# A change to a kernel

A Trainium2 kernel in Tile for eight cores. Each change is traced through the code before it is run; then its result is given, and at the end why.

## The reference

~~~python
import numpy as np
import jax
import jax.numpy as jnp
def _softmax(x, axis=-1):
    return jax.nn.softmax(x, axis=axis)
def _gelu(x):
    return jax.nn.gelu(x, approximate=True)
def _silu(x):
    return jax.nn.silu(x)
def _sigmoid(x):
    return jax.nn.sigmoid(x)
def _layernorm(x, axis=-1, eps=1e-5):
    m = jnp.mean(x, axis=axis, keepdims=True)
    v = jnp.var(x, axis=axis, keepdims=True)
    return (x - m) / jnp.sqrt(v + eps)
def _scatter_add(tgt, idx, src, axis=0):
    return tgt.at[idx].add(src)
def _segment_sum(src, seg, n):
    return jax.ops.segment_sum(src, seg, n)
kernel_name = 'mk_conv_preact_d1_conv_nchw64_8447ec'
def setup_float32(seed: int = 0):
    np.random.seed(seed)
    _w = jnp.asarray
    def _rec_inputs():
        import jax
        import jax.numpy as jnp
        _gk = jax.random.key(0)
        x = -0.0009438 + 1 * jax.random.normal(jax.random.fold_in(_gk, 1), (2, 64, 96, 96), jnp.float32)
        return x
    x = _rec_inputs()
    def _L0_conv_setup():
        import jax, jax.numpy as jnp
        import numpy as np
        C = 64
        def conv1x1(x, w, b):
            return jnp.einsum('bchw,oc->bohw', x, w) + b[None, :, None, None]
        key = jax.random.key(0)
        ks = jax.random.split(key, 7)
        B, H, W = (2, 96, 96)
        s = 1.0 / np.sqrt(C)
        return {'frame': jax.random.normal(ks[0], (B, C, H, W), dtype=jnp.float32), 'theta_w': jax.random.uniform(ks[1], (C, C), jnp.float32, -s, s), 'theta_b': jax.random.uniform(ks[2], (C,), jnp.float32, -s, s), 'phi_w': jax.random.uniform(ks[3], (C, C), jnp.float32, -s, s), 'phi_b': jax.random.uniform(ks[4], (C,), jnp.float32, -s, s), 'W_w': jax.random.uniform(ks[5], (C, C), jnp.float32, -s, s), 'W_b': jax.random.uniform(ks[6], (C,), jnp.float32, -s, s)}
    _L0_conv_all = _L0_conv_setup()
    _L0_conv_in = {k: v for k, v in _L0_conv_all.items() if k in ('theta_w', 'theta_b', 'phi_w', 'phi_b', 'W_w', 'W_b', )}
    del _L0_conv_all
    return {
        "x": x,
        "L0_conv_theta_w": _L0_conv_in["theta_w"],
        "L0_conv_theta_b": _L0_conv_in["theta_b"],
        "L0_conv_phi_w": _L0_conv_in["phi_w"],
        "L0_conv_phi_b": _L0_conv_in["phi_b"],
        "L0_conv_W_w": _L0_conv_in["W_w"],
        "L0_conv_W_b": _L0_conv_in["W_b"],
    }
def reference_float32(x, L0_conv_theta_w, L0_conv_theta_b, L0_conv_phi_w, L0_conv_phi_b, L0_conv_W_w, L0_conv_W_b):
    import jax
    import jax.numpy as jnp
    def _L0_conv_ref(frame, theta_w, theta_b, phi_w, phi_b, W_w, W_b):
        import jax, jax.numpy as jnp
        import numpy as np
        C = 64
        def conv1x1(x, w, b):
            return jnp.einsum('bchw,oc->bohw', x, w) + b[None, :, None, None]
        B, Cc, H, Wd = frame.shape
        N = H * Wd
        x = conv1x1(frame, theta_w, theta_b).reshape(B, Cc, N).transpose(0, 2, 1)
        y = conv1x1(frame, phi_w, phi_b).reshape(B, Cc, N)
        scores = jnp.einsum('bnc,bcm->bnm', x, y)
        attn = jax.nn.softmax(scores, axis=1)
        z = jnp.einsum('bnm,bnc->bmc', attn.transpose(0, 2, 1).transpose(0, 2, 1), x)
        z = jnp.einsum('bnm,bmc->bnc', attn, x)
        z = z.transpose(0, 2, 1).reshape(B, Cc, H, Wd)
        return conv1x1(z, W_w, W_b)
    def _gn(v, G=32, eps=1e-5):
        B_, C_, H_, W_ = v.shape
        g = v.reshape(B_, G, C_ // G, H_, W_)
        m = jnp.mean(g, axis=(2, 3, 4), keepdims=True)
        s = jnp.var(g, axis=(2, 3, 4), keepdims=True)
        return ((g - m) / jnp.sqrt(s + eps)).reshape(v.shape)
    def _ln_c(v, eps=1e-6):
        m = jnp.mean(v, axis=1, keepdims=True)
        s = jnp.var(v, axis=1, keepdims=True)
        return (v - m) / jnp.sqrt(s + eps)
    def _ln_t(v, eps=1e-5):
        m = jnp.mean(v, axis=-1, keepdims=True)
        s = jnp.var(v, axis=-1, keepdims=True)
        return (v - m) / jnp.sqrt(s + eps)
    def _to_tokens(v):
        B_, C_, H_, W_ = v.shape
        return v.reshape(B_, C_, H_ * W_).transpose(0, 2, 1)
    def _from_tokens(t, like):
        B_, C_, H_, W_ = like.shape
        return t.transpose(0, 2, 1).reshape(B_, C_, H_, W_)
    x = x + _L0_conv_ref(_gn(x), L0_conv_theta_w, L0_conv_theta_b, L0_conv_phi_w, L0_conv_phi_b, L0_conv_W_w, L0_conv_W_b)
    return x
_drawn_inputs = setup_float32
def setup_float32(seed=0):
    import zlib
    import numpy as np
    out = dict(_drawn_inputs(seed))
    spreads = {}
    factors = {}
    for name, (base, spread) in spreads.items():
        noise = np.random.default_rng([zlib.crc32(name.encode()), seed]).standard_normal(out[name].shape)
        drawn = base * np.exp(spread * noise) if base else spread * noise
        out[name] = jnp.asarray(drawn.astype(out[name].dtype))
    for name, factor in factors.items():
        out[name] = (out[name] * factor).astype(out[name].dtype)
    return out
def setup_inputs():
    return {k: jnp.asarray(v).astype(jnp.bfloat16) for k, v in setup_float32(0).items()}
def reference(**inputs):
    out = reference_float32(**{k: v.astype(jnp.float32) for k, v in inputs.items()})
    return jax.tree.map(lambda v: v.astype(jnp.bfloat16), out)
~~~

## The kernel

This version passes the check below.

~~~python
from concourse import bass, mybir
from concourse.libnrt import (
    PhysicalAddress,
    get_dma_mask_from_physical,
    logical_to_physical_core_id,
)
FP32 = mybir.dt.float32
BF16 = mybir.dt.bfloat16
I32 = mybir.dt.int32
ACT = mybir.ActivationFunctionType
ALU = mybir.AluOpType
AX = mybir.AxisListType
PE = mybir.EngineType.PE
ACTE = mybir.EngineType.Activation
DVE = mybir.EngineType.DVE
POOL = mybir.EngineType.Pool
SP = mybir.EngineType.SP
NB = 2
C = 64
N = 9216
HN = N // 2
NQ = N // 8
HQ = NQ // 2
STAGES = [(0, 4 * k, 4) for k in range(9)] + [(1, 4 * k, 4) for k in range(3)] + [
    (1, 12 + 2 * k, 2) for k in range(11)] + [(1, 34, 1), (1, 35, 1)]
EPS = 1e-5
LIMIT = 1e30
ALAG = 8
NE = 7
PIECES = [[(0, 0, 512, 0, 0, 0), (0, 512, 512, 1, 0, 1), (0, 1024, 128, 2, 0, 0), (1, 0, 128, 2, 128, 0)],
          [(1, 128, 512, 0, 0, 1), (1, 640, 512, 1, 0, 0)]]
SPAN = [(0, 1280), (1280, 2304)]
PIECES3 = [[(0, 0, 512, 0, 0, 0), (0, 512, 512, 1, 0, 1), (0, 1024, 128, 2, 0, 0)],
           [(1, 0, 512, 0, 0, 1), (1, 512, 512, 1, 0, 0)],
           [(1, 1024, 128, 0, 0, 0)]]
SPAN3 = [(0, 1152), (1152, 2176), (2176, 2304)]
def input_shard_spec():
    return {}
def kernel(tc, ins, outs):
    nc = tc.nc
    x = ins["x"]
    tw, tb = ins["L0_conv_theta_w"], ins["L0_conv_theta_b"]
    pw, pb = ins["L0_conv_phi_w"], ins["L0_conv_phi_b"]
    ww, wb = ins["L0_conv_W_w"], ins["L0_conv_W_b"]
    out = outs[0]
    xf = x.rearrange("b c h w -> b c (h w)")
    of = out.rearrange("b c h w -> b c (h w)")
    groups8 = [list(range(8))]
    with tc.sbuf_pool(name="const", bufs=1) as cp, \
         tc.sbuf_pool(name="small", bufs=3) as sp, \
         tc.sbuf_pool(name="ebuf", bufs=1) as ep, \
         tc.psum_pool(name="ps", bufs=1) as pp:
        def ctile(shape, dt, name):
            return cp.tile(shape, dt, name=name)
        xq = [ctile([128, HQ], BF16, f"xq{b}") for b in range(NB)]
        xd = [ctile([128, NQ], BF16, f"xd{b}") for b in range(NB)]
        xr = [ctile([128, HN], BF16, f"xr{b}") for b in range(NB)]
        wts = ctile([C, 3, C], BF16, "wts")
        bia = ctile([C, 2], BF16, "bia")
        wbb = ctile([128, 1], BF16, "wbb")
        def load_q(b):
            nc.sync.dma_start(out=xq[b][:],
                              in_=xf[b, :, bass.ds(no[0], NQ)].rearrange("c (h f) -> h c f", h=2))
        def load_d(b):
            for h in range(2):
                nc.sync.dma_start(out=xd[b][h * C:(h + 1) * C, :], in_=xf[b, :, bass.ds(no[0], NQ)])
        def load_r(b, lo, hi):
            nc.sync.dma_start(out=xr[b][:, lo:hi], in_=xf[b].rearrange("c (h f) -> h c f", h=2)[:, :, lo:hi])
        ri = ctile([128, 128], I32, "ri")
        ci = ctile([128, 128], I32, "ci")
        rj = ctile([128, 128], I32, "rj")
        cj = ctile([128, 128], I32, "cj")
        eq = ctile([128, 128], FP32, "eq")
        gmat = ctile([128, 128], BF16, "gmat")
        cmat = ctile([128, 128], BF16, "cmat")
        bmask = ctile([128, 128], FP32, "bmask")
        idd = ctile([C, 2, C], BF16, "idd")
        half = ctile([128, 1], FP32, "half")
        ceps = ctile([128, 3], FP32, "ceps")
        tbb = ctile([128, 128], BF16, "tbb")
        wT4 = ctile([128, 4, C], BF16, "wT4")
        SB = [pp.tile([128, 3, 512], FP32, name="SA"), pp.tile([128, 2, 512], FP32, name="SB")]
        ZB = [pp.tile([128, 512], FP32, name=f"Z{p}") for p in range(2)]
        Z = [z[:, 0:HQ // 2] for z in ZB]
        U = pp.tile([128, 512], FP32, name="U")
        V = U
        d_ = [dict() for _ in range(NB)]
        def stats_local(b):
            st = ctile([128, 2, 6], FP32, f"st{b}")
            for k in range(2):
                nc.vector.bn_stats(out=st[:, k, :], in_=xq[b][:, k * (HQ // 2):(k + 1) * (HQ // 2)])
            al = ctile([128, 8, 12], FP32, f"stall{b}")
            with tc.collective(replica_groups=groups8, shared_outs=[al[:]], sems=1) as cc:
                inc = cc.remote_dma_broadcast_einops(al[:], st[:].rearrange("p a b -> p (a b)"),
                                                     remote_sem=cc.sems[0], repeat="R p f -> S p R f")
                cc.wait_inc(cc.sems[0], inc, acquire=[al[:]])
            d_[b]["stall"] = al
        def stats_a(b):
            d = d_[b]
            mv = ctile([128, 2], FP32, f"mv{b}")
            hl = ctile([128, 2, 2], BF16, f"hl{b}")
            nc.vector.bn_aggr(out=mv[:], in_=d["stall"][:].rearrange("p a b -> p (a b)"))
            nc.vector.scalar_tensor_tensor(out=mv[:, 1:2], in0=mv[:, 0:1], scalar=mv[:, 0:1],
                                           in1=mv[:, 1:2], op0=ALU.mult, op1=ALU.add)
            nc.vector.tensor_copy(out=hl[:, 0, :], in_=mv[:])
            nc.vector.tensor_sub(hl[:, 1, :], mv[:], hl[:, 0, :])
            d["hl"] = hl
        def stats_b(b, ps):
            hl = d_[b]["hl"]
            for k in range(2):
                nc.tensor.matmul(ps[:, 0:2], lhsT=gmat[:], rhs=hl[:, k, :], start=(k == 0), stop=(k == 1))
            for k in range(2):
                nc.tensor.matmul(ps[:, 2:3], lhsT=cmat[:], rhs=hl[:, k, 0:1], start=(k == 0), stop=(k == 1))
        def stats_c(b, ps):
            gs = ctile([128, 3], FP32, f"gs{b}")
            nc.vector.tensor_tensor(out=gs[:], in0=ps[:, 0:3], in1=ceps[:], op=ALU.add)
            var = ctile([128, 1], FP32, f"var{b}")
            nc.vector.scalar_tensor_tensor(out=var[:], in0=gs[:, 0:1], scalar=gs[:, 0:1], in1=gs[:, 1:2],
                                           op0=ALU.mult, op1=ALU.subtract)
            nc.vector.tensor_scalar(out=var[:], in0=var[:], scalar1=-EPS, scalar2=-1.0, op0=ALU.min, op1=ALU.mult)
            rstd = ctile([128, 1], FP32, f"rstd{b}")
            nc.gpsimd.tensor_tensor(out=rstd[:], in0=var[:], in1=half[:], op=ALU.pow)
            d_[b].update(gs=gs, rstd=rstd, xc=ctile([128, NQ], BF16, f"xc{b}"),
                         u=ctile([128, 2, HN], BF16, f"u{b}"))
        def norm_m(b, lo, hi, eng):
            sl = xr[b][:, lo:hi]
            eng.tensor_scalar(out=sl, in0=sl, scalar1=d_[b]["gs"][:, 0:1], scalar2=d_[b]["rstd"][:],
                              op0=ALU.subtract, op1=ALU.mult)
        def norm_n(b, lo, hi, eng):
            eng.tensor_scalar(out=d_[b]["xc"][:, lo:hi], in0=xd[b][:, lo:hi], scalar1=d_[b]["gs"][:, 2:3],
                              scalar2=d_[b]["rstd"][:], op0=ALU.subtract, op1=ALU.mult)
        def u_both(b, lo, hi, ps):
            d = d_[b]
            w = hi - lo
            for k in range(2):
                nc.tensor.matmul(ps[:, k * w:(k + 1) * w], lhsT=mt0[:, k, :], rhs=xr[b][:, lo:hi],
                                 start=True, stop=True)
            nc.vector.tensor_scalar(out=d["u"][:, :, lo:hi], in0=ps[:, 0:2 * w].rearrange("p (k w) -> p k w", k=2),
                                    scalar1=cst[:], scalar2=None, op0=ALU.add)
        def u_mm(G, ps):
            b, k = divmod(G, 9)
            nc.tensor.matmul(ps[:], lhsT=mt0[:, 0, :], rhs=xr[b][:, k * 512:(k + 1) * 512], start=True, stop=True)
        def u_out(G, ps):
            b, k = divmod(G, 9)
            u = d_[b]["u"]
            sl = slice(k * 512, (k + 1) * 512)
            nc.vector.tensor_scalar(out=u[:, 0, sl], in0=ps[:], scalar1=cst[:], scalar2=None, op0=ALU.add)
            for h in range(2):
                nc.sync.dma_start(out=u[(1 - h) * C:(2 - h) * C, 1, sl], in_=u[h * C:(h + 1) * C, 0, sl])
        def v_mm(g, lo, dst):
            b, j0, nb = STAGES[g]
            n = min(2, nb)
            nc.tensor.matmul(dst[:, lo * 128:(lo + n) * 128], lhsT=tbb[:],
                             rhs=wT4[:, 0:2 * n, :].rearrange("p a b -> p (a b)"), start=True, stop=False)
            for j in range(lo, lo + n):
                m = (j0 + j) * 128
                nc.tensor.matmul(dst[:, j * 128:(j + 1) * 128], lhsT=xr[b][:, m:m + 128], rhs=pt0[:],
                                 start=False, stop=(j == lo + n - 1))
        free = list(range(NE))
        ebuf = {}
        sums = {}
        land = {}
        trees = {}
        vts = {}
        extra = ctile([128, 2], FP32, "extra")
        alltot = ctile([128, 2 * N // 128], FP32, "alltot")
        def quad(b, T):
            return ebuf[b, T // 4][1]
        def scores(g, t, acc):
            b, j0, nb = STAGES[g]
            d = d_[b]
            T = 2 * j0 + t
            if T % 4 == 0:
                jb = free.pop(0)
                ebuf[b, T // 4] = (jb, ep.tile([128, 4, NQ], BF16, name=f"e{jb}"))
            if t == 0:
                sums[g] = sp.tile([128, 2 * nb], FP32, name=f"sums{nb}")
            ef = quad(b, T)[:].rearrange("p a b -> p (a b)")
            off = (T % 4) // 2 * 2 * NQ
            col = (T // 2) * 128
            steps = [t % 2] if not acc else ([0] if t % 2 == 0 else [1, 2])
            for k in steps:
                sb = SB[k % 2]
                lo, hi = (SPAN3 if acc else SPAN)[k]
                for h, c0, w, bank, bc, r in (PIECES3 if acc else PIECES)[k]:
                    nc.tensor.matmul(sb[:, bank, bc:bc + w],
                                     lhsT=d["u"][r * C:(r + 1) * C, int(r != h), col:col + 128],
                                     rhs=d["xc"][r * C:(r + 1) * C, c0:c0 + w], start=True, stop=True)
                kw = {}
                if acc:
                    kw = dict(accum_out=sums[g][:, t:t + 1] if k < 2 else extra[:, 0:1])
                nc.scalar.activation(out=ef[:, off + lo:off + hi],
                                     in_=sb[:].rearrange("p a b -> p (a b)")[:, 0:hi - lo], func=ACT.Exp, **kw)
        def extra_sum(g, t):
            nc.vector.tensor_add(sums[g][:, t:t + 1], sums[g][:, t:t + 1], extra[:, 0:1])
        def tree_pool(g, t):
            b, j0, _ = STAGES[g]
            T = 2 * j0 + t
            w = NQ // 2
            tp = sp.tile([128, w], BF16, name="treep", bufs=3)
            e = quad(b, T)
            nc.gpsimd.tensor_tensor(out=tp[:], in0=e[:, T % 4, 0:w], in1=e[:, T % 4, w:2 * w], op=ALU.add)
            trees[g, t] = tp
        def tree_head(g, t, n):
            b, j0, _ = STAGES[g]
            T = 2 * j0 + t
            w = NQ // 2
            e = quad(b, T)
            tr = sp.tile([128, n, w], BF16, name=f"tree0_{n}", bufs=2 if n == 3 else 1)
            q = T % 4
            nc.vector.tensor_tensor(out=tr[:], in0=e[:, q:q + n, 0:w], in1=e[:, q:q + n, w:2 * w], op=ALU.add)
            trees[g, t] = tr
        def tree_steps(g, t, n, npool):
            st = {}
            def first():
                w = NQ // 4
                nxt = sp.tile([128, n, w], BF16, name=f"tree1_{n}", bufs=1)
                tr = trees[g, t + npool]
                nc.vector.tensor_tensor(out=nxt[:, npool:n], in0=tr[:, :, 0:w], in1=tr[:, :, w:2 * w], op=ALU.add)
                for k in range(npool):
                    tp = trees[g, t + k]
                    nc.vector.tensor_tensor(out=nxt[:, k], in0=tp[:, 0:w], in1=tp[:, w:2 * w], op=ALU.add)
                st["p"] = nxt
            def more(lv):
                w = NQ >> (lv + 1)
                nxt = sp.tile([128, n, w], BF16, name=f"tree{lv}_{n}", bufs=1)
                nc.vector.tensor_tensor(out=nxt[:], in0=st["p"][:, :, 0:w], in1=st["p"][:, :, w:2 * w], op=ALU.add)
                st["p"] = nxt
            def last():
                nc.vector.reduce_sum(out=sums[g][:, t:t + n], in_=st["p"][:], axis=AX.X)
            return [first, lambda: more(2), lambda: more(3), last]
        def gather_sums(g):
            w = 2 * STAGES[g][2]
            L = ctile([128, 8, w], FP32, f"land{g}")
            with tc.collective(replica_groups=groups8, shared_outs=[L[:]], sems=1) as cc:
                inc = cc.remote_dma_broadcast_einops(L[:], sums[g][:], remote_sem=cc.sems[0],
                                                     repeat="R p f -> S p R f")
                cc.wait_inc(cc.sems[0], inc, acquire=[L[:]])
            land[g] = L
        def norm_steps(g, src):
            st = {}
            w = 2 * STAGES[g][2]
            first = sum(2 * st_[2] for st_ in STAGES[:g])
            def total():
                st["tot"] = alltot[:, first:first + w]
                nc.vector.reduce_sum(out=st["tot"], in_=land[g][:].rearrange("p r t -> p t r"), axis=AX.X)
            def recip():
                st["rec"] = sp.tile([128, w], FP32, name=f"rec{w}")
                nc.vector.reciprocal(out=st["rec"][:], in_=st["tot"])
            def scale():
                vts[g] = sp.tile([128, w, C], BF16, name=f"vt{w}")
                nc.vector.tensor_tensor(out=vts[g][:], in0=src[:, 0:w * C].rearrange("p (t c) -> p t c", t=w),
                                        in1=st["rec"][:].unsqueeze(2).to_broadcast([128, w, C]), op=ALU.mult)
            return [total, recip, scale]
        def av(g, t, p):
            b, j0, _ = STAGES[g]
            T = 2 * j0 + t
            e = quad(b, T)
            w = HQ // 2
            for h in range(2):
                lo = h * HQ + p * w
                nc.tensor.matmul(ZB[p][h * C:(h + 1) * C, 0:w], lhsT=vts[g][:, t, :], rhs=e[:, T % 4, lo:lo + w],
                                 start=(T == 0), stop=(T == N // 128 - 1))
            if T % 4 == 3 and p == 1:
                free.append(ebuf[b, T // 4][0])
        mine = [[ctile([128, HQ // 2], BF16, f"mine{b}{p}") for p in range(2)] for b in range(NB)]
        every = [ctile([128, 8, HQ // 2], BF16, f"every{k}") for k in range(4)]
        def evac(b, p):
            w = HQ // 2
            nc.vector.scalar_tensor_tensor(out=mine[b][p][:], in0=Z[p], scalar=wbd[:],
                                           in1=xq[b][:, p * w:(p + 1) * w], op0=ALU.add, op1=ALU.add)
        def deliver(b):
            w = HQ // 2
            pieces = [(p, h) for p in range(2) for h in range(2)]
            with tc.collective(replica_groups=groups8, shared_outs=[e[:] for e in every], sems=4,
                               alternate_barrier_sems=True) as cc:
                for arm in tc.SwitchCoreId([POOL, SP], n=256):
                    rank = arm.logical % 8
                    phys = [logical_to_physical_core_id(arm.logical - rank + r, arm.node_id_4, trn_type="TRN2")
                            for r in range(8)]
                    root = PhysicalAddress.from_phys(phys[0], node_id=arm.node_id_4)
                    for k, (p, h) in enumerate(pieces):
                        rows = slice(h * C, (h + 1) * C)
                        cc.remote_dma(every[k][rows, rank, :], mine[b][p][rows, :], remote_sem=cc.sems[k],
                                      pid=root.pnc, routing_id=root.rid,
                                      dma_engine_mask=get_dma_mask_from_physical(arm.pa.phys, phys[0]))
                    if rank:
                        continue
                    due = sum(bin(get_dma_mask_from_physical(q, phys[0])).count("1") for q in phys)
                    for k, (p, h) in enumerate(pieces):
                        rows = slice(h * C, (h + 1) * C)
                        cc.wait_inc(cc.sems[k], due, acquire=[every[k][rows]])
                    for k, (p, h) in enumerate(pieces):
                        nc.sync.dma_start(
                            out=of[b].rearrange("c (r h f) -> h c r f", r=8, h=2)[h, :, :, p * w:(p + 1) * w],
                            in_=every[k][h * C:(h + 1) * C])
        junk = ctile([128, 512], BF16, "junk")
        def warm(n):
            for _ in range(n):
                nc.tensor.matmul(ZB[1][:], lhsT=junk[:, 0:128], rhs=junk[:], start=True, stop=True)
        pid = nc.sync.partition_id()
        no = [nc.sync.snap(pid * NQ + h * HQ) for h in range(2)]
        with tc.manual_schedule(engines={PE, ACTE, DVE, POOL, SP}):
            nc.gpsimd.iota(ri[:], [[0, 128]], base=0, channel_multiplier=1)
            nc.gpsimd.iota(ci[:], [[1, 128]], base=0, channel_multiplier=0)
            nc.scalar.preload_act_table(ACT.Exp)
            load_q(0)
            nc.gpsimd.dma_start(out=wts[:, 0, :], in_=tw[:, :])
            nc.gpsimd.dma_start(out=wts[:, 1, :], in_=pw[:, :])
            nc.gpsimd.dma_start(out=bia[:, 1:2], in_=pb[:].rearrange("(c o) -> c o", o=1))
            load_r(0, 0, 512)
            load_d(0)
            load_q(1)
            load_r(0, 512, 2560)
            load_r(0, 2560, HN)
            load_d(1)
            nc.sync.dma_start(out=wts[:, 2, :], in_=ww[:, :])
            nc.sync.dma_start(out=bia[:, 0:1], in_=tb[:].rearrange("(c o) -> c o", o=1))
            for h in range(2):
                nc.sync.dma_start(out=wbb[h * C:(h + 1) * C, :], in_=wb[:].rearrange("(c o) -> c o", o=1))
            nc.vector.memset(junk[:], 0.0)
            nc.vector.memset(half[:], -0.5)
            nc.vector.memset(ceps[:], 0.0)
            nc.vector.memset(ceps[:, 1:2], EPS)
            nc.vector.memset(tbb[:], 0.0)
            nc.vector.memset(wT4[:], 0.0)
            nc.vector.tensor_scalar(out=rj[:], in0=ri[:], scalar1=63, scalar2=None, op0=ALU.bitwise_and)
            nc.vector.tensor_scalar(out=cj[:], in0=ci[:], scalar1=63, scalar2=None, op0=ALU.bitwise_and)
            nc.vector.tensor_tensor(out=eq[:], in0=rj[:], in1=cj[:], op=ALU.is_equal)
            nc.vector.tensor_scalar(out=cmat[:], in0=eq[:], scalar1=0.5, scalar2=None, op0=ALU.mult)
            nc.vector.tensor_scalar(out=rj[:], in0=rj[:], scalar1=1, scalar2=None, op0=ALU.logical_shift_right)
            nc.vector.tensor_scalar(out=cj[:], in0=cj[:], scalar1=1, scalar2=None, op0=ALU.logical_shift_right)
            nc.vector.tensor_tensor(out=eq[:], in0=rj[:], in1=cj[:], op=ALU.is_equal)
            nc.vector.tensor_scalar(out=gmat[:], in0=eq[:], scalar1=0.25, scalar2=None, op0=ALU.mult)
            nc.vector.tensor_scalar(out=rj[:], in0=ri[:], scalar1=64, scalar2=None, op0=ALU.bitwise_and)
            nc.vector.tensor_scalar(out=cj[:], in0=ci[:], scalar1=64, scalar2=None, op0=ALU.bitwise_and)
            nc.vector.tensor_tensor(out=bmask[:], in0=rj[:], in1=cj[:], op=ALU.is_equal)
            nc.vector.tensor_tensor(out=idd[:, 0, :], in0=ri[0:C, 0:C], in1=ci[0:C, 0:C], op=ALU.is_equal)
            nc.vector.tensor_copy(out=idd[:, 1, :], in_=idd[:, 0, :])
            mt0 = ctile([128, 2, 128], BF16, "mt0")
            pt0 = ctile([128, 128], BF16, "pt0")
            wtd = ctile([C, 2, 2, C], BF16, "wtd")
            cst = ctile([128, 1], FP32, "cst")
            wbd = ctile([128, 1], FP32, "wbd")
            nc.vector.tensor_copy(out=wtd[:, 0], in_=wts[:, 0, :].unsqueeze(1).to_broadcast([C, 2, C]))
            nc.vector.tensor_copy(out=wtd[:, 1], in_=wts[:, 1, :].unsqueeze(1).to_broadcast([C, 2, C]))
            thd = wtd[:, 0].rearrange("p a b -> p (a b)")
            phd = wtd[:, 1].rearrange("p a b -> p (a b)")
            warm(7)
            nc.tensor.matmul(U[:, 0:128], lhsT=phd, rhs=thd, start=True, stop=True)
            nc.tensor.matmul(U[:, 128:129], lhsT=thd, rhs=bia[:, 1:2], start=True, stop=True)
            stats_local(0)
            nc.vector.tensor_tensor(out=mt0[:, 0, :], in0=U[:, 0:128], in1=bmask[:], op=ALU.mult)
            nc.vector.tensor_tensor(out=mt0[:, 1, :], in0=U[:, 0:128], in1=mt0[:, 0, :], op=ALU.subtract)
            nc.vector.tensor_copy(out=cst[:], in_=U[:, 128:129])
            stats_a(0)
            warm(5)
            stats_b(0, ZB[0])
            warm(4)
            stats_c(0, ZB[0])
            norm_m(0, 0, 128, nc.vector)
            norm_n(0, 0, NQ, nc.vector)
            u_both(0, 0, 128, ZB[0])
            warm(1)
            def setup(slot):
                if slot == 0:
                    norm_m(0, 128, 512, nc.vector)
                elif slot == 1:
                    u_both(0, 128, 320, U)
                    u_both(0, 320, 512, ZB[0])
                    norm_m(0, 512, 1024, nc.vector)
                elif slot == 3:
                    u_mm(1, U)
                    u_out(1, U)
                    norm_m(0, 1024, 1536, nc.vector)
                elif slot == 4:
                    nc.tensor.matmul(ZB[0][0:C, 0:128], lhsT=wts[:, 2, :], rhs=idd[:].rearrange("p a b -> p (a b)"),
                                     start=True, stop=True)
                    nc.vector.tensor_copy(
                        out=wT4[0:C].rearrange("p (a b) c -> p a (b c)", a=2),
                        in_=ZB[0][0:C, 0:128].unsqueeze(1).to_broadcast([C, 2, 128]))
                    nc.vector.tensor_copy(out=tbb[0:C, :], in_=bia[:, 0:1].to_broadcast([C, 128]))
                elif slot == 5:
                    u_mm(2, U)
                    u_out(2, U)
                    nc.vector.tensor_copy(out=wbd[:], in_=wbb[:])
                    norm_m(0, 1536, 2048, nc.vector)
                elif slot == 6:
                    nc.tensor.matmul(ZB[0][:, 0:128], lhsT=thd, rhs=wT4[0:C, 0:2, :].rearrange("p a b -> p (a b)"),
                                     start=True, stop=True)
                    nc.vector.tensor_tensor(out=pt0[:], in0=ZB[0][:, 0:128], in1=bmask[:], op=ALU.mult)
                    load_r(1, 0, HN)
                elif slot == 10:
                    stats_local(1)
                elif slot == 13:
                    stats_a(1)
                elif slot == 14:
                    stats_b(1, ZB[0])
                    stats_c(1, ZB[0])
                if slot % 8 == 6 and slot // 8 <= 4:
                    k = slot // 8 + 4
                    norm_m(0, k * 512, (k + 1) * 512, nc.gpsimd)
                if slot in (31, 39):
                    norm_n(1, (slot - 31) // 8 * HQ, (slot - 23) // 8 * HQ, nc.gpsimd)
                if slot >= 46 and slot % 8 in (6, 7):
                    k = 2 * (slot // 8 - 5) + slot % 8 - 6
                    if k < 9:
                        norm_m(1, k * 512, (k + 1) * 512, nc.gpsimd)
                if 0 < slot < 16:
                    warm(1)
            plan = {}
            def at(when, fn, *a):
                plan.setdefault(when, []).append(lambda: fn(*a))
            def interleave(when, first, second):
                for k in range(max(len(first), len(second))):
                    for lst in (first, second):
                        if k < len(lst):
                            at(when, lst[k])
            bases = []
            n = 0
            for _, _, nb in STAGES:
                bases.append(n)
                n += 2 * nb
            TOTAL = n
            last = len(STAGES) - 1
            for G in range(3, 18):
                w = 8 * G - 15 if G < 15 else 106 + 4 * (G - 15)
                at(w, u_mm, G, U)
                at(w + 0.2, u_out, G, U)
            full = [g for g, st in enumerate(STAGES) if st[2] == 4]
            quads = [g for g, st in enumerate(STAGES) if st[2] == 2]
            gx, gy, gz = last - 2, last - 1, last
            for g in full:
                base, end = bases[g], bases[g] + 8
                at(base + 1, tree_pool, g, 0)
                at(base + 3.5, tree_head, g, 1, 3)
                at(base + 5, tree_pool, g, 4)
                at(base + 7.5, tree_head, g, 5, 3)
                steps = tree_steps(g, 4, 4, 1)
                at(end + 1.1, steps[0])
                for f in steps[1:]:
                    at(end + 1.3, f)
                at(end + 1.3, gather_sums, g)
                if g == 0:
                    for f in tree_steps(g, 0, 4, 1):
                        at(base + 4, f)
                at(end + (4 if g == 0 else 3), v_mm, g, 0, V)
                at(end + 5, v_mm, g, 2, V)
                interleave(end + 5, tree_steps(g + 1, 0, 4, 1), norm_steps(g, V))
            for g in quads:
                base, end = bases[g], bases[g] + 4
                at(base + 1, tree_pool, g, 0)
                at(base + 3.5, tree_head, g, 1, 3)
                at(end + 1.3, gather_sums, g)
                if g == gx:
                    continue
                at(end + 3, v_mm, g, 0, V)
                interleave(end + 5, tree_steps(g + 1, 0, 4, 1), norm_steps(g, V))
            steps = tree_steps(gy, 0, 2, 0)
            at(bases[gz] + 0.3, tree_head, gy, 0, 2)
            for f in steps:
                at(bases[gz] + 0.4, f)
            at(bases[gz] + 0.4, gather_sums, gy)
            at(TOTAL, v_mm, gx, 0, U)
            at(TOTAL, v_mm, gy, 0, U[:, 256:384])
            at(TOTAL, v_mm, gz, 0, U[:, 384:512])
            for f in norm_steps(gx, U):
                at(TOTAL, f)
            at(TOTAL, extra_sum, gz, 1)
            at(TOTAL, gather_sums, gz)
            for f in norm_steps(gy, U[:, 256:384]):
                at(TOTAL + 1, f)
            for f in norm_steps(gz, U[:, 384:512]):
                at(TOTAL + 1, f)
            for g, n in ((gx, 4), (gy, 2)):
                for t in range(n):
                    for p in range(2):
                        at(TOTAL + 2, av, g, t, p)
            for p in range(2):
                for t in range(2):
                    at(TOTAL + 3 + p, av, gz, t, p)
                at(TOTAL + 3 + p, evac, NB - 1, p)
            at(TOTAL + 5, deliver, NB - 1)
            queue = []
            for g in range(gx):
                nt = 2 * STAGES[g][2]
                ready = bases[g] + nt + (9 if g == 0 else 8 if nt == 8 else 7)
                if STAGES[g][0] == 1:
                    ready = max(ready, 90)
                queue += [(ready, g, t) for t in range(nt)]
            w = 17
            idle = []
            while queue:
                k = 0
                most = 2 if w < 90 or w % 4 else 3
                while queue and k < most and queue[0][0] <= w:
                    _, g, t = queue.pop(0)
                    for p in range(2):
                        at(min(w, TOTAL + 0.5), av, g, t, p)
                    k += 1
                    if t == 7 and g == 8:
                        for p in range(2):
                            at(w + 0.1, evac, 0, p)
                        at(w + 1, deliver, 0)
                w += 1 if w == 17 and False else 2 if w != 23 else 1
            def run(lim):
                for w in sorted(k for k in plan if k <= lim):
                    for f in plan.pop(w):
                        f()
            slot = 0
            for g, (b, j0, nb) in enumerate(STAGES):
                for t in range(2 * nb):
                    scores(g, t, g >= last)
                    setup(slot)
                    run(slot + 0.5)
                    slot += 1
            run(10 ** 6)
            inr = sp.tile([128, 2 * N // 128], FP32, name="inr", bufs=1)
            inr1 = sp.tile([128, 1], FP32, name="inr1", bufs=1)
            inrb = sp.tile([128, 1], BF16, name="inrb", bufs=1)
            ones = sp.tile([128, 1], BF16, name="ones", bufs=1)
            redo = sp.tile([1, 1], I32, name="redo", bufs=1)
            nc.vector.memset(ones[:], 1.0)
            nc.vector.tensor_scalar(out=inr[:], in0=alltot[:], scalar1=LIMIT, scalar2=None, op0=ALU.is_lt)
            nc.vector.tensor_reduce(out=inr1[:], in_=inr[:], axis=AX.X, op=ALU.min)
            nc.vector.tensor_copy(out=inrb[:], in_=inr1[:])
            nc.tensor.matmul(U[0:1, 0:1], lhsT=inrb[:], rhs=ones[:], start=True, stop=True)
            nc.vector.tensor_scalar(out=redo[:], in0=U[0:1, 0:1], scalar1=127.5, scalar2=None, op0=ALU.is_lt)
        again = nc.values_load(redo[0:1, 0:1], skip_runtime_bounds_check_because="only compared with zero")
        with tc.If(again > 0):
            zsum = ctile([128, HN], FP32, "zsum")
            ub = ctile([128, 2, 128], BF16, "ub")
            xb = ctile([128, 128], BF16, "xb")
            mx = ctile([128, 6], FP32, "mx")
            sm = ctile([128, 6], FP32, "sm")
            nmx = ctile([128, 1], FP32, "nmx")
            tt = ctile([128, 1], FP32, "tt")
            rr = ctile([128, 1], FP32, "rr")
            vf = ctile([128, C], BF16, "vf")
            ef = [ep.tile([128, HN], BF16, name=f"e{k}") for k in range(3)]
            SA = SB[0]
            def raw(b, h, i):
                for j in range(3):
                    r, blk = divmod(3 * i + j, 9)
                    nc.tensor.matmul(SA[:, j, :], lhsT=ub[r * C:(r + 1) * C, int(r != h), :],
                                     rhs=xr[b][r * C:(r + 1) * C, blk * 512:(blk + 1) * 512], start=True, stop=True)
            for b in range(NB):
                nc.vector.memset(zsum[:], 0.0)
                with tc.For_i(0, HN, 128) as m:
                    nc.vector.tensor_copy(out=ub[:], in_=d_[b]["u"][:, :, bass.ds(m, 128)])
                    nc.vector.tensor_copy(out=xb[:], in_=xr[b][:, bass.ds(m, 128)])
                    for h in range(2):
                        for i in range(6):
                            raw(b, h, i)
                            nc.vector.reduce_max(out=mx[:, i:i + 1], in_=SA[:].rearrange("p a b -> p (a b)"), axis=AX.X)
                        nc.vector.reduce_max(out=nmx[:], in_=mx[:], axis=AX.X)
                        nc.vector.tensor_scalar(out=nmx[:], in0=nmx[:], scalar1=-1.0, scalar2=None, op0=ALU.mult)
                        for i in range(6):
                            raw(b, h, i)
                            r, off = divmod(3 * i, 9)
                            nc.scalar.activation(out=ef[r][:, off * 512:(off + 3) * 512],
                                                 in_=SA[:].rearrange("p a b -> p (a b)"), func=ACT.Exp,
                                                 bias=nmx[:], accum_out=sm[:, i:i + 1])
                        nc.vector.reduce_sum(out=tt[:], in_=sm[:], axis=AX.X)
                        nc.vector.reciprocal(out=rr[:], in_=tt[:])
                        nc.tensor.matmul(U[:, 0:C], lhsT=tbb[:], rhs=wT4[:, 0, :], start=True, stop=False)
                        nc.tensor.matmul(U[:, 0:C], lhsT=xb[:], rhs=pt0[:, h * C:(h + 1) * C], start=False, stop=True)
                        nc.vector.tensor_scalar(out=vf[:], in0=U[:, 0:C], scalar1=rr[:], scalar2=None, op0=ALU.mult)
                        for blk in range(9):
                            zt = ZB[blk % 2]
                            sl = slice(blk * 512, (blk + 1) * 512)
                            for r in range(2):
                                nc.tensor.matmul(zt[r * C:(r + 1) * C, :], lhsT=vf[:], rhs=ef[r][:, sl],
                                                 start=True, stop=True)
                            nc.vector.tensor_tensor(out=zsum[:, sl], in0=zt[:], in1=zsum[:, sl], op=ALU.add)
                for h in range(2):
                    nc.sync.dma_start(out=ef[0][h * C:(h + 1) * C, :], in_=xf[b, :, h * HN:(h + 1) * HN])
                nc.vector.scalar_tensor_tensor(out=ef[2][:], in0=zsum[:], scalar=wbd[:], in1=ef[0][:],
                                               op0=ALU.add, op1=ALU.add)
                for h in range(2):
                    nc.sync.dma_start(out=of[b, :, h * HN:(h + 1) * HN], in_=ef[2][h * C:(h + 1) * C, :])
~~~

## The check

Each version is built for the chip and then run in the instruction-level simulator with its race detector on. The run must end, and the outputs must be finite and agree with the reference within bounds. A version can fail by a data race, a semaphore race, a deadlock, NaN or inf, wrong values, a read of memory that it has not written, or a refusal by the build. The simulator fills memory that was never written with NaN and refuses most reads of bytes that still belong to an earlier tile. Tile gives a tile its slot at its first write; tiles of one tag take their slots in the order in which the code first writes them, while other ready work may be reordered; a deadlock over slots is found when the kernel is built.

## Change 1, to the kernel above

~~~diff
--- before.py
+++ after.py
@@ -25,15 +25,10 @@
     (1, 12 + 2 * k, 2) for k in range(11)] + [(1, 34, 1), (1, 35, 1)]
 EPS = 1e-5
 LIMIT = 1e30
-ALAG = 8
-NE = 7
+NE = 6
 PIECES = [[(0, 0, 512, 0, 0, 0), (0, 512, 512, 1, 0, 1), (0, 1024, 128, 2, 0, 0), (1, 0, 128, 2, 128, 0)],
           [(1, 128, 512, 0, 0, 1), (1, 640, 512, 1, 0, 0)]]
 SPAN = [(0, 1280), (1280, 2304)]
-PIECES3 = [[(0, 0, 512, 0, 0, 0), (0, 512, 512, 1, 0, 1), (0, 1024, 128, 2, 0, 0)],
-           [(1, 0, 512, 0, 0, 1), (1, 512, 512, 1, 0, 0)],
-           [(1, 1024, 128, 0, 0, 0)]]
-SPAN3 = [(0, 1152), (1152, 2176), (2176, 2304)]
 def input_shard_spec():
     return {}
 def kernel(tc, ins, outs):
@@ -162,75 +157,55 @@
         land = {}
         trees = {}
         vts = {}
-        extra = ctile([128, 2], FP32, "extra")
+        unread = ctile([128, NQ], BF16, "unread")
         alltot = ctile([128, 2 * N // 128], FP32, "alltot")
         def quad(b, T):
             return ebuf[b, T // 4][1]
-        def scores(g, t, acc):
+        def scores(g, t, again):
             b, j0, nb = STAGES[g]
             d = d_[b]
             T = 2 * j0 + t
             if T % 4 == 0:
                 jb = free.pop(0)
                 ebuf[b, T // 4] = (jb, ep.tile([128, 4, NQ], BF16, name=f"e{jb}"))
+            acc = g == len(STAGES) - 1
             if t == 0:
-                sums[g] = sp.tile([128, 2 * nb], FP32, name=f"sums{nb}")
+                sums[g] = sp.tile([128, 4 if acc else 2 * nb], FP32, name="sumsz" if acc else f"sums{nb}")
+                if acc:
+                    nc.gpsimd.memset(sums[g][:, 1:2], 0.0)
             ef = quad(b, T)[:].rearrange("p a b -> p (a b)")
             off = (T % 4) // 2 * 2 * NQ
             col = (T // 2) * 128
-            steps = [t % 2] if not acc else ([0] if t % 2 == 0 else [1, 2])
-            for k in steps:
-                sb = SB[k % 2]
-                lo, hi = (SPAN3 if acc else SPAN)[k]
-                for h, c0, w, bank, bc, r in (PIECES3 if acc else PIECES)[k]:
-                    nc.tensor.matmul(sb[:, bank, bc:bc + w],
-                                     lhsT=d["u"][r * C:(r + 1) * C, int(r != h), col:col + 128],
-                                     rhs=d["xc"][r * C:(r + 1) * C, c0:c0 + w], start=True, stop=True)
-                kw = {}
-                if acc:
-                    kw = dict(accum_out=sums[g][:, t:t + 1] if k < 2 else extra[:, 0:1])
-                nc.scalar.activation(out=ef[:, off + lo:off + hi],
-                                     in_=sb[:].rearrange("p a b -> p (a b)")[:, 0:hi - lo], func=ACT.Exp, **kw)
-        def extra_sum(g, t):
-            nc.vector.tensor_add(sums[g][:, t:t + 1], sums[g][:, t:t + 1], extra[:, 0:1])
-        def tree_pool(g, t):
+            sb = SB[t % 2]
+            lo, hi = SPAN[t % 2]
+            for h, c0, w, bank, bc, r in PIECES[t % 2][0:2] * again + PIECES[t % 2]:
+                nc.tensor.matmul(sb[:, bank, bc:bc + w],
+                                 lhsT=d["u"][r * C:(r + 1) * C, int(r != h), col:col + 128],
+                                 rhs=d["xc"][r * C:(r + 1) * C, c0:c0 + w], start=True, stop=True)
+            kw = dict(accum_out=sums[g][:, 2:3]) if acc and t == 1 else {}
+            nc.scalar.activation(out=ef[:, off + lo:off + hi],
+                                 in_=sb[:].rearrange("p a b -> p (a b)")[:, 0:hi - lo], func=ACT.Exp, **kw)
+        def total_of(src, dst):
+            w = src.shape[-1]
+            nc.vector.tensor_scalar(out=unread[:, 0:w], in0=src, scalar1=1.0, scalar2=0.0, op0=ALU.mult, op1=ALU.add,
+                                    accum_out=dst)
+        def sum_tile(g, t, w=NQ, col=None):
+            b, j0, _ = STAGES[g]
+            T = 2 * j0 + t
+            col = t if col is None else col
+            total_of(quad(b, T)[:, T % 4, 0:w], sums[g][:, col:col + 1])
+        def halve(g, t):
             b, j0, _ = STAGES[g]
             T = 2 * j0 + t
             w = NQ // 2
-            tp = sp.tile([128, w], BF16, name="treep", bufs=3)
+            tp = sp.tile([128, w], BF16, name="halves", bufs=3)
             e = quad(b, T)
             nc.gpsimd.tensor_tensor(out=tp[:], in0=e[:, T % 4, 0:w], in1=e[:, T % 4, w:2 * w], op=ALU.add)
             trees[g, t] = tp
-        def tree_head(g, t, n):
-            b, j0, _ = STAGES[g]
-            T = 2 * j0 + t
-            w = NQ // 2
-            e = quad(b, T)
-            tr = sp.tile([128, n, w], BF16, name=f"tree0_{n}", bufs=2 if n == 3 else 1)
-            q = T % 4
-            nc.vector.tensor_tensor(out=tr[:], in0=e[:, q:q + n, 0:w], in1=e[:, q:q + n, w:2 * w], op=ALU.add)
-            trees[g, t] = tr
-        def tree_steps(g, t, n, npool):
-            st = {}
-            def first():
-                w = NQ // 4
-                nxt = sp.tile([128, n, w], BF16, name=f"tree1_{n}", bufs=1)
-                tr = trees[g, t + npool]
-                nc.vector.tensor_tensor(out=nxt[:, npool:n], in0=tr[:, :, 0:w], in1=tr[:, :, w:2 * w], op=ALU.add)
-                for k in range(npool):
-                    tp = trees[g, t + k]
-                    nc.vector.tensor_tensor(out=nxt[:, k], in0=tp[:, 0:w], in1=tp[:, w:2 * w], op=ALU.add)
-                st["p"] = nxt
-            def more(lv):
-                w = NQ >> (lv + 1)
-                nxt = sp.tile([128, n, w], BF16, name=f"tree{lv}_{n}", bufs=1)
-                nc.vector.tensor_tensor(out=nxt[:], in0=st["p"][:, :, 0:w], in1=st["p"][:, :, w:2 * w], op=ALU.add)
-                st["p"] = nxt
-            def last():
-                nc.vector.reduce_sum(out=sums[g][:, t:t + n], in_=st["p"][:], axis=AX.X)
-            return [first, lambda: more(2), lambda: more(3), last]
+        def sum_halves(g, t):
+            total_of(trees[g, t][:], sums[g][:, t:t + 1])
         def gather_sums(g):
-            w = 2 * STAGES[g][2]
+            w = sums[g].shape[1]
             L = ctile([128, 8, w], FP32, f"land{g}")
             with tc.collective(replica_groups=groups8, shared_outs=[L[:]], sems=1) as cc:
                 inc = cc.remote_dma_broadcast_einops(L[:], sums[g][:], remote_sem=cc.sems[0],
@@ -243,7 +218,11 @@
             first = sum(2 * st_[2] for st_ in STAGES[:g])
             def total():
                 st["tot"] = alltot[:, first:first + w]
-                nc.vector.reduce_sum(out=st["tot"], in_=land[g][:].rearrange("p r t -> p t r"), axis=AX.X)
+                if land[g].shape[2] == w:
+                    nc.vector.reduce_sum(out=st["tot"], in_=land[g][:].rearrange("p r t -> p t r"), axis=AX.X)
+                else:
+                    nc.vector.reduce_sum(out=st["tot"], in_=land[g][:].rearrange("p r (t k) -> p t r k", k=2),
+                                         axis=AX.XY)
             def recip():
                 st["rec"] = sp.tile([128, w], FP32, name=f"rec{w}")
                 nc.vector.reciprocal(out=st["rec"][:], in_=st["tot"])
@@ -389,14 +368,15 @@
                     nc.tensor.matmul(ZB[0][:, 0:128], lhsT=thd, rhs=wT4[0:C, 0:2, :].rearrange("p a b -> p (a b)"),
                                      start=True, stop=True)
                     nc.vector.tensor_tensor(out=pt0[:], in0=ZB[0][:, 0:128], in1=bmask[:], op=ALU.mult)
-                    load_r(1, 0, HN)
                 elif slot == 10:
                     stats_local(1)
-                elif slot == 13:
+                elif slot == 20:
                     stats_a(1)
-                elif slot == 14:
-                    stats_b(1, ZB[0])
-                    stats_c(1, ZB[0])
+                elif slot in (21, 25, 29):
+                    load_r(1, (slot - 21) // 4 * 1536, (slot - 17) // 4 * 1536)
+                elif slot == 24:
+                    stats_b(1, U)
+                    stats_c(1, U)
                 if slot % 8 == 6 and slot // 8 <= 4:
                     k = slot // 8 + 4
                     norm_m(0, k * 512, (k + 1) * 512, nc.gpsimd)
@@ -406,7 +386,7 @@
                     k = 2 * (slot // 8 - 5) + slot % 8 - 6
                     if k < 9:
                         norm_m(1, k * 512, (k + 1) * 512, nc.gpsimd)
-                if 0 < slot < 16:
+                if 0 < slot < 13:
                     warm(1)
             plan = {}
             def at(when, fn, *a):
@@ -423,86 +403,63 @@
                 n += 2 * nb
             TOTAL = n
             last = len(STAGES) - 1
-            for G in range(3, 18):
-                w = 8 * G - 15 if G < 15 else 106 + 4 * (G - 15)
+            for G, w in zip(range(3, 18), (14, 22, 30, 38, 46, 54, 62, 64, 70, 72, 78, 80, 86, 88, 94)):
                 at(w, u_mm, G, U)
                 at(w + 0.2, u_out, G, U)
-            full = [g for g, st in enumerate(STAGES) if st[2] == 4]
-            quads = [g for g, st in enumerate(STAGES) if st[2] == 2]
             gx, gy, gz = last - 2, last - 1, last
-            for g in full:
-                base, end = bases[g], bases[g] + 8
-                at(base + 1, tree_pool, g, 0)
-                at(base + 3.5, tree_head, g, 1, 3)
-                at(base + 5, tree_pool, g, 4)
-                at(base + 7.5, tree_head, g, 5, 3)
-                steps = tree_steps(g, 4, 4, 1)
-                at(end + 1.1, steps[0])
-                for f in steps[1:]:
-                    at(end + 1.3, f)
-                at(end + 1.3, gather_sums, g)
-                if g == 0:
-                    for f in tree_steps(g, 0, 4, 1):
-                        at(base + 4, f)
-                at(end + (4 if g == 0 else 3), v_mm, g, 0, V)
-                at(end + 5, v_mm, g, 2, V)
-                interleave(end + 5, tree_steps(g + 1, 0, 4, 1), norm_steps(g, V))
-            for g in quads:
-                base, end = bases[g], bases[g] + 4
-                at(base + 1, tree_pool, g, 0)
-                at(base + 3.5, tree_head, g, 1, 3)
-                at(end + 1.3, gather_sums, g)
-                if g == gx:
-                    continue
-                at(end + 3, v_mm, g, 0, V)
-                interleave(end + 5, tree_steps(g + 1, 0, 4, 1), norm_steps(g, V))
-            steps = tree_steps(gy, 0, 2, 0)
-            at(bases[gz] + 0.3, tree_head, gy, 0, 2)
-            for f in steps:
-                at(bases[gz] + 0.4, f)
-            at(bases[gz] + 0.4, gather_sums, gy)
-            at(TOTAL, v_mm, gx, 0, U)
-            at(TOTAL, v_mm, gy, 0, U[:, 256:384])
-            at(TOTAL, v_mm, gz, 0, U[:, 384:512])
-            for f in norm_steps(gx, U):
-                at(TOTAL, f)
-            at(TOTAL, extra_sum, gz, 1)
-            at(TOTAL, gather_sums, gz)
-            for f in norm_steps(gy, U[:, 256:384]):
-                at(TOTAL + 1, f)
-            for f in norm_steps(gz, U[:, 384:512]):
-                at(TOTAL + 1, f)
+            for g, (b, _, nb) in enumerate(STAGES):
+                nt = 2 * nb
+                base, end = bases[g], bases[g] + nt
+                for t in range(nt if g < gz else 0):
+                    if t % 4 == 0 and nt >= 4:
+                        at(base + t + 0.9, halve, g, t)
+                        at(base + t + 1.92, sum_halves, g, t)
+                    else:
+                        at(base + t + 0.9, sum_tile, g, t)
+                if g == gz:
+                    at(base + 0.9, sum_tile, g, 0)
+                    at(base + 0.92, sum_tile, g, 1, 128, 3)
+                at(end - 0.06, gather_sums, g)
+                if g < gx:
+                    for lo in range(0, nb, 2):
+                        at(end + 2, v_mm, g, lo, V)
+                    for f in norm_steps(g, V):
+                        at(end + 1.97 if nt == 4 else end + 2.3, f)
+            us = {gx: U[:, 0:256], gy: U[:, 256:384], gz: U[:, 384:512]}
+            for g in us:
+                at(bases[gz], v_mm, g, 0, us[g])
+            for g, w in ((gx, bases[gz] + 0.1), (gy, TOTAL), (gz, TOTAL + 1)):
+                for f in norm_steps(g, us[g]):
+                    at(w, f)
             for g, n in ((gx, 4), (gy, 2)):
                 for t in range(n):
                     for p in range(2):
-                        at(TOTAL + 2, av, g, t, p)
+                        at(TOTAL - 0.5 if g == gx else TOTAL, av, g, t, p)
             for p in range(2):
                 for t in range(2):
-                    at(TOTAL + 3 + p, av, gz, t, p)
-                at(TOTAL + 3 + p, evac, NB - 1, p)
-            at(TOTAL + 5, deliver, NB - 1)
+                    at(TOTAL + 2, av, gz, t, p)
+                at(TOTAL + 2, evac, NB - 1, p)
+            at(TOTAL + 3, deliver, NB - 1)
             queue = []
             for g in range(gx):
                 nt = 2 * STAGES[g][2]
-                ready = bases[g] + nt + (9 if g == 0 else 8 if nt == 8 else 7)
+                ready = bases[g] + nt + 5
                 if STAGES[g][0] == 1:
-                    ready = max(ready, 90)
+                    ready = max(ready, 87)
                 queue += [(ready, g, t) for t in range(nt)]
-            w = 17
-            idle = []
+            w = 13
             while queue:
                 k = 0
-                most = 2 if w < 90 or w % 4 else 3
-                while queue and k < most and queue[0][0] <= w:
+                while queue and k < (3 if 93 < w < 103 else 2) and queue[0][0] <= w:
                     _, g, t = queue.pop(0)
                     for p in range(2):
-                        at(min(w, TOTAL + 0.5), av, g, t, p)
+                        at(min(w, TOTAL - 0.6), av, g, t, p)
                     k += 1
                     if t == 7 and g == 8:
                         for p in range(2):
                             at(w + 0.1, evac, 0, p)
                         at(w + 1, deliver, 0)
-                w += 1 if w == 17 and False else 2 if w != 23 else 1
+                w += 2
             def run(lim):
                 for w in sorted(k for k in plan if k <= lim):
                     for f in plan.pop(w):
@@ -510,7 +467,7 @@
             slot = 0
             for g, (b, j0, nb) in enumerate(STAGES):
                 for t in range(2 * nb):
-                    scores(g, t, g >= last)
+                    scores(g, t, int(84 <= slot < 87))
                     setup(slot)
                     run(slot + 0.5)
                     slot += 1
~~~

### Trace

1. Hunks in order.
 - Constants: `NE = 6`; `ALAG`, `PIECES3` and `SPAN3` removed. This touches the tags e0..e6.
 - `unread` (2304 bytes per partition) replaces `extra`.
 - `scores`: one split for every stage, a repeat count `again`, and for the last stage a four-column `sumsz` with a memset and an ACT `accum_out`.
 - Tree helpers become `total_of`, `sum_tile`, `halve` (tag "halves") and `sum_halves`.
 - `gather_sums` takes its width from the tile; `total` gains an XY reduction.
 - `setup`: batch-1 load and statistics move, the latter to U; `warm` stops sooner.
 - Plan: new keys for `u_mm`, sums, gathers, `v_mm`, `norm_steps`, `av`, the tail.
 - Caller: `again` is set for slots 84 to 86.

2. Ring of six. Bases: g0..g11 at 0, 8, ..., 88; g12..g22 at 96, 100, ..., 136; gy=23 at 140; gz=24 at 142; TOTAL=144. Quad Q pops at slot 4Q, so for Q≥6 quad Q-6 must already be appended.
 - First trips: g0 is ready at 13, two tiles per w=13, 15, 17, 19; quad 0 is appended at 15, needed at 24.
 - Middle: g9 is ready at 87; quad 18 ends at 89 (needed 96), quad 19 at 93 (needed 100), quad 20 at 97 with three per step (needed 104).
 - Late: g12 ends at 111 (quad 24, needed 120); quad 29 ends at 131, needed by quad 35 at 140.
 `free` never empties, and each reuse follows its last emitted reader, so no slot cycle arises here.

3. Last-stage sums. `sum_tile` g,0 writes column 0, the GpSimd memset column 1, ACT column 2, and `sum_tile, g, 1, 128, 3` column 3. SPAN[1] begins at 1280, which is 128 into the second tile, so columns 2 and 3 together cover it. The view `"p r (t k) -> p t r k"` pairs (0,1) and (2,3). All four columns are written before the gather at 143.94, since 142.92 is the latest sum key. The memset is SBUF only, so GpSimd is legal.

4. Other sums. For nt=8, tile 7 is summed at end-0.1 and `sum_halves` for t=4 runs at base+5.92, both before end-0.06. For nt=4 the half runs at base+1.92. Every column has a writer: `halve` for t%4==0, otherwise `sum_tile`. `accum_out` lands in FP32 `sums`; the discarded `unread` is BF16. Closed by those keys.

5. Setup moves. `load_r(1, ...)` at 21, 25, 29 covers 0..1536, 1536..3072, 3072..4608. `norm_m(1)` starts at slot 46, and `stats_c(1, U)` at 24 precedes `norm_n(1)` at 31. U at slot 24 lies between `u_out` at 22.2 and `v_mm` at 26. `warm` writes ZB[1] last at slot 12; the first `av` is at 13. No Z data is lost.

6. `u_mm` keys. G=9 at 62 reads batch-1 block 0, normalised at 46; G=17 at 94 reads block 8, normalised at 78. In U: does any `u_mm` fall between a `v_mm` and its `scale`? Full stages write V at base+10 and scale at base+10.3, i.e. 10, 18, ..., 98, all in one `run`. The `u_mm` keys 14, 22, ..., 94 avoid those pairs.

7. The same question for quads, g12..g21. The lines are `at(end + 2, v_mm, g, lo, V)` and `at(end + 1.97 if nt == 4 else end + 2.3, f)`. With nt=4 the normalisation key is below the matmul key. `run` walks `sorted(k for k in plan if k <= lim)`. For g12, end=100, keys 101.97 and 102. Slot 101 stops at 101.5, so both run in slot 102, with 101.97 first: `total`, `recip`, `scale`, and only then `v_mm`.

8. What does that `scale` read? `src[:, 0:w * C]` is V columns 0..255. U was last written by `v_mm` of g11 at 98, all 512 columns, scaled at 98.3. So `vts[12]` holds the values of g11's first four tiles multiplied by g12's reciprocals. The bytes are written and finite, so neither a read of unwritten memory nor NaN follows.

9. Middle trip: g16 has base 112, end 116. `scale` at 117.97 reads what `v_mm` of g15 left at 114. Last trip: g21, end 136, scales at 137.97 from g20's values of 134; its own `v_mm` at 138 is never read before 142 overwrites U. Could a dependency restore the intended order? The code is under `manual_schedule`, and Tile's tracked dependencies follow the traced order: `scale` is an earlier reader, `v_mm` a later writer. The order is fixed as written, with no race, only the wrong source.

10. Effect. Ten stages of four tiles, 40 of batch 1's 72 half-tile groups, enter `av` with another position's projected values. Normalised scores are peaked (their spread is several units), so a shifted value vector destroys the alignment between weights and values. The error is of the order of the attention term, not rounding.

11. Tail. At 142 `v_mm` for gx, gy, gz fills U columns 0..255, 256..383, 384..511. Each group is complete before the next start flag clears the bank's bits, and as the Trainium skill's PSUM page has it, clearing touches bits and not data. gx scales at 142.1, gy at 144, gz at 145, all after their matmuls. `av` for g20 and g21 is capped at 143.4, before gx at 143.5. Only gz carries T=71 and the stop flag, last.

12. `again` in slots 84 to 86 repeats the first two pieces with start=True; each repeat overwrites identical values. It is harmless.

13. Weighing: ring, gathers, U sharing in full stages and tail hold. The certain fault on every schedule is the quad stages' `scale` being traced before their own `v_mm`. The forecast is a run that ends with finite outputs, batch 1 disagreeing with the reference. The remaining doubt is only whether the bounds, which are not printed, would tolerate it.

Verdict before the run: it gives wrong values (chance of passing: 5 in 100).

### Result

The version gave wrong values.

~~~text
AssertionError: relative error 7.964480e-02 > 2e-2
assert 0.07964480296827355 < 0.02
~~~

## Trying a fix

Steps 7 to 9 found this fault; 7.964480e-02 against 2e-2 is the wrong V values of g12 to g21. The repair puts the three `norm_steps` after `v_mm` at `end + 2`. Moving their key keeps every matmul where the change put it, and full stages already use it.

~~~diff
--- before.py
+++ after.py
@@ -425,5 +425,5 @@
                         at(end + 2, v_mm, g, lo, V)
                     for f in norm_steps(g, V):
-                        at(end + 1.97 if nt == 4 else end + 2.3, f)
+                        at(end + 2.3, f)
             us = {gx: U[:, 0:256], gy: U[:, 256:384], gz: U[:, 384:512]}
             for g in us:
~~~

For g12 to g21 the matmul runs at 102 to 138 and `scale` at 102.3 to 138.3, before any other write of U; the last `u_mm` is at 94. The first `av` of g12 is due at 105 or later, and g21's `scale` precedes its readiness at 141. Three `vt4` slots suffice: g15 scales at 114.3, after g12's last `av` at 111. A fault hidden by the wrong values, in the tail or the ring, is the remaining risk. Chance of passing: 90 in 100.

The patched version passed the check.

The run confirms that issuing `norm_steps` after the stage's own `v_mm` brings the output within 2e-2; the patched version was not run on a chip. The patch cures the fault and gives up no part of the change: keys 101.97 and 102.3 both come due in slot 102, so only the order inside the slot differs. The tail's keys already put each `scale` after its matmul, so no other place needs mending.

## Why change 1 failed

The rule comes from the code: `run` issues the plan in key order, and a read traced before a write gets the older data. Before the change, `v_mm` at `end + 3` and the normalisation at `end + 5` kept the two in order for every four-tile stage that normalised in V.

A chip would read the same stale columns, since the program itself holds this order (not run).

The trace in hindsight. Step 7 decided it by setting 101.97 against 102, and steps 8 and 9 named the stale source rightly.

One side remark is loose. Step 4 gives `halve` to every t%4==0, but the test also asks `nt >= 4`: gy's tile 0 is summed whole by `sum_tile` at 140.9, so its column still has a writer.

Step 10's "spread is several units" and its size of error were estimates, not counted from the code; the measured 0.0796 settles the overall size, not the spread. The doubt about the bounds in step 13 is settled by 2e-2. The patched version keeps the ring of six, the new sums, the moved setup and the tail unchanged, so none of them fails this check.

To carry over. When a change rewrites the keys of a plan that is run in sorted order, work out for each stage size the key of every producer and of its consumer, and check that the producer's is smaller, or equal with the producer added to the plan first, above all where both share one reused PSUM buffer that still holds finite older data.
